# A change to a kernel

A Trainium2 kernel in Tile. Each change is traced through the code before it is run; then its result is given, and at the end why.

## The inputs

The reference program's inputs, by name, type and shape:

~~~text
x: float32 [128, 128, 128, 1]
L0_tok_w1: float32 [8, 8, 1, 64]
L0_tok_g1: float32 [64]
L0_tok_b1: float32 [64]
L0_tok_m1: float32 [64]
L0_tok_v1: float32 [64]
L0_tok_w2: float32 [4, 4, 64, 256]
L0_tok_g2: float32 [256]
L0_tok_b2: float32 [256]
L0_tok_m2: float32 [256]
L0_tok_v2: float32 [256]
L0_attn_Wq: float32 [256, 256]
L0_attn_Wk: float32 [256, 256]
L0_attn_Wv: float32 [256, 256]
L0_attn_w_mlp: float32 [32]
L0_attn_b_mlp: float32 [1]
L0_ffn_norm_w: float32 [256]
L0_ffn_router_w: float32 [4, 256]
L0_ffn_router_b: float32 [4]
L0_ffn_qkv_w: float32 [4, 192, 64]
L0_ffn_proj_w: float32 [4, 64, 64]
L0_ffn_proj_b: float32 [4, 64]
L0_ffn_out_w: float32 [256, 256]
L1_attn_Wq: float32 [256, 256]
L1_attn_bq: float32 [256]
L1_attn_Wk: float32 [256, 256]
L1_attn_bk: float32 [256]
L1_attn_Wv: float32 [256, 256]
L1_attn_bv: float32 [256]
L1_ffn_gate_w: float32 [256, 8]
L1_ffn_gate_b: float32 [8]
L1_ffn_w1: float32 [8, 256, 1024]
L1_ffn_b1: float32 [8, 1024]
L1_ffn_w2: float32 [8, 1024, 256]
L1_ffn_b2: float32 [8, 256]
~~~

## The kernel

This version passes the check below. Parts that the changes do not touch are left out, as marked.

~~~python
from contextlib import ExitStack
import numpy as np
import concourse.bass as bass
import concourse.tile as tile
from concourse import mybir
from concourse.bass_types import dram_disjoint_views
from concourse.masks import make_identity
from concourse._compat import with_exitstack
F32 = mybir.dt.float32
I32 = mybir.dt.int32
AF = mybir.ActivationFunctionType
ALU = mybir.AluOpType
AX = mybir.AxisListType
PSUM = bass.MemoryType.PSUM
DRAM = bass.MemoryType.DRAM
P = 128
B = 128
T = 64
D = 256
LN_EPS = 1e-5
BN_EPS = 1e-3
E, CAP, F = 8, 1280, 1024
# ... lines 23 to 29 left out
        self.ident = const.tile([P, P], F32, name="ident")
        make_identity(nc, self.ident)
        self.nhalf = const.tile([P, T], F32, name="nhalf")
# ... lines 33 to 39 left out
def bcast(ap, axis, n):
    v = ap.unsqueeze(axis)
    shape = list(v.shape)
    shape[axis] = n
    return v.to_broadcast(shape)
def tokenizer(c, x, w1, bn1, w2, bn2):
    tc, nc, h2 = c.tc, c.nc, c.h2
    N = B // 2
    with (
# ... lines 49 to 54 left out
        tc.tile_pool(name="tp2", bufs=3, space=PSUM) as ps2,
    ):
        rows = {}
        def load(r, eng=nc.sync):
            rows[r] = xt = xp.tile([P, 8, B], F32, tag="xt", name="xt")
            eng.dma_start(xt, x[r])
# ... lines 61 to 96 left out
                pa = ps1.tile([P, 4, B], F32, tag="pa", name="pa")
# ... lines 98 to 211 left out
def relu_attention(c, wqkv, wmlp, bmlp):
    tc, nc, h2 = c.tc, c.nc, c.h2
    NB = 16
    NP = NB // 2
    with (
        tc.tile_pool(name="aw", bufs=1) as wp,
        tc.tile_pool(name="an", bufs=2) as np_,
        tc.tile_pool(name="ab", bufs=2) as bp,
        tc.tile_pool(name="aat", bufs=1) as atp,
        tc.tile_pool(name="amv", bufs=3) as mvp,
        tc.tile_pool(name="amg", bufs=5) as mgp,
        tc.tile_pool(name="ama", bufs=3) as map_,
        tc.tile_pool(name="ae", bufs=2) as ep,
        tc.tile_pool(name="aps", bufs=2, space=PSUM) as pss,
        tc.tile_pool(name="apc", bufs=2, space=PSUM) as psc,
        tc.tile_pool(name="apq", bufs=3, space=PSUM) as psq,
        tc.tile_pool(name="apt", bufs=1, space=PSUM) as pst,
    ):
# ... lines 230 to 250 left out
                    self.mv = np_.tile([P, NP, 2], F32, tag="mv", name="mv")
# ... lines 252 to 256 left out
                    self.rs = np_.tile([P, NP], F32, tag="rs", name="rs")
# ... lines 258 to 277 left out
            def transpose(self, i):
                if i == 0:
                    self.xT = bp.tile([P, 2, NP, P], F32, tag="xT", name="xT")
                self.ps["x", i] = pt = psq.tile([P, 2, 2, P], F32, tag="pq", name="pt")
                for fc in range(2):
                    for n in range(2):
                        nc.tensor.transpose(
                            pt[:, fc, n], self.xn[:, 2 * i + n, fc * P : fc * P + P], c.ident
                        )
            def transposed(self, i, vector=False):
                copy = nc.vector.tensor_copy if vector else nc.scalar.copy
                copy(self.xT[:, :, 2 * i : 2 * i + 2], self.ps.pop(("x", i)))
# ... lines 290 to 304 left out
            def values(self, i):
                self.ps["v", i] = pv = psq.tile([P, 2, D], F32, tag="pq", name="pv")
                for j in range(2):
                    for fi in range(2):
                        nc.tensor.matmul(
                            pv[:, j],
                            self.xT[:, fi, 2 * i + j],
                            w[:, fi, 2 * D : 3 * D],
                            start=(fi == 0),
                            stop=(fi == 1),
                        )
# ... lines 316 to 375 left out
            def added(self, i):
                hv = h2[:, self.p0 + 2 * i : self.p0 + 2 * i + 2].rearrange("p n (d g) -> p n d g", g=8)
                pt = self.ps.pop(("h", i))
                nc.vector.tensor_add(hv, hv, pt.rearrange("p n (g d) -> p n d g", d=32))
        class Chunk:
# ... lines 381 to 385 left out
            def begin(self):
                self.sc = pss.tile([P, 8, T], F32, tag="sc", name="sc")
                nc.tensor.matmul(self.sc, c.ident, bcast(self.blk.kb, 1, 8), start=True, stop=False)
# ... lines 389 to 432 left out
            def transpose(self):
                self.pt = pt = pst.tile([P, 8, 64], F32, tag="pt", name="pt")
                rows = c.ident.rearrange("p (a b r) -> p b a r", b=2, r=32)
                for j in range(8):
                    for par in range(2):
                        nc.tensor.matmul(
                            pt[par * 64 : par * 64 + 64, j], self.e[:, j], rows[:, par], start=True, stop=True
                        )
            def transposed(self):
                blk, q0 = self.blk, self.q0
                if q0 == 0:
                    blk.at = atp.tile([P, 64, T], F32, tag="at", name="at")
                nc.scalar.copy(blk.at[:, :, q0 : q0 + 8], self.pt.rearrange("p q c -> p c q"))
        blocks = [Block(b0) for b0 in range(0, B, NB)]
        work = {}
        def at(n, place, *steps):
            work.setdefault((n, place), []).extend(steps)
# ... lines 450 to 608 left out
def expert_attention(c, hd, normw, wr, br, wqkv, wvT, wproj, bproj, wout):
    tc, nc, h2 = c.tc, c.nc, c.h2
    SCALE = float(1.0 / np.sqrt(np.float32(32)))
    NP = B // 2
    NB = 4
    with (
        tc.tile_pool(name="fw", bufs=1) as wp,
        tc.tile_pool(name="fb", bufs=3) as bp,
        tc.tile_pool(name="fn", bufs=2) as np_,
        tc.tile_pool(name="fv", bufs=3) as vp,
        tc.tile_pool(name="fe", bufs=4) as ep,
        tc.tile_pool(name="fps", bufs=2, space=PSUM) as pss,
        tc.tile_pool(name="fpq", bufs=4, space=PSUM) as psq,
    ):
# ... lines 623 to 633 left out
        wv = wp.tile([32, 8, 64], F32, name="wv")
# ... lines 635 to 657 left out
        pb = psq.tile([4, D], F32, tag="pq", name="pb")
        for fc in range(2):
# ... lines 660 to 669 left out
        class Block:
            def __init__(self, p0):
                self.p0, self.gT = p0, gTs[p0 // NB % 3]
            def statistics(self, n0):
                if n0 == 0:
                    self.mv = np_.tile([P, NB, 2], F32, tag="mv", name="mv")
# ... lines 676 to 679 left out
            def factors(self):
                self.rs = rs = np_.tile([P, NB], F32, tag="rs", name="rs")
                self.ra = ra = np_.tile([P, NB], F32, tag="ra", name="ra")
                self.mr = mr = np_.tile([P, NB], F32, tag="mr", name="mr")
                mean, var = self.mv[:, :, 0], self.mv[:, :, 1]
# ... lines 685 to 702 left out
            def transpose(self, fc):
                self.pt = psq.tile([P, NB, P], F32, tag="pq", name="ptx")
                for n in range(NB):
                    nc.tensor.transpose(self.pt[:, n], self.xn[:, n, fc * P : fc * P + P], c.ident)
            def transposed(self, fc):
                if fc == 0:
                    self.xT = bp.tile([P, 2, NB, P], F32, tag="xT", name="xT")
                nc.scalar.activation(self.xT[:, fc], self.pt, AF.Copy, scale=nw[:, fc : fc + 1])
            def logits(self):
                self.pg = pg = psq.tile([P, NB, 4], F32, tag="pq", name="pg")
# ... lines 713 to 728 left out
            def gates(self):
                nc.gpsimd.tensor_mul(self.gate, self.gate, bcast(self.gm, 2, 4))
# ... lines 731 to 733 left out
            def gates_transposed(self):
                nc.scalar.copy(self.gT[0 : 4 * NB, :], self.pgt)
        class Pair:
            def __init__(self, p, blk):
# ... lines 738 to 740 left out
                self.qk = vp.tile([P, 4, 2, 2, P], F32, tag="qk", name="qk", bufs=2)
                self.v = vp.tile([P, 4, 2, D], F32, tag="v", name="v")
            def queries_keys(self, fc):
# ... lines 744 to 754 left out
            def values(self, fc):
# ... lines 756 to 767 left out
                for par in range(2):
                    copy = nc.scalar.copy if fc == 0 else nc.vector.tensor_copy
                    copy(self.v[:, 2 * fc + par], pv[par])
            def scores(self):
# ... lines 772 to 801 left out
            def transposed(self, x):
                e = self.e.pop(x)
                self.pT[x] = pT = ep.tile([P, 2, 4, P], F32, tag="pT", name="pT")
                for h in range(2):
                    pt = psq.tile([P, 4, P], F32, tag="pq", name="pt")
                    for cq in range(4):
                        i = h * 8 + cq * 2
                        nc.tensor.transpose(
                            pt[:, cq, :], e[:, i : i + 2, :].rearrange("p e s -> p (e s)"), c.ident
                        )
                    nc.scalar.copy(pT[:, h], pt)
            def mixed(self):
# ... lines 814 to 828 left out
            def output(self):
                p = self.p
                po = psq.tile([P, D], F32, tag="pq", name="po")
# ... lines 832 to 842 left out
        def at(n, place, f, *a):
            key = (n, place) if n >= 0 else "first"
            work.setdefault(key, []).append(lambda: f(*a))
# ... lines 846 to 867 left out
        with tc.manual_schedule():
# ... lines 869 to 872 left out
            for p in range(NP):
# ... lines 874 to 896 left out
                if old:
                    old.mixed()
                if new:
                    new.values(0)
                    new.values(1)
                if old:
                    old.output()
                do((p, "PE"))
                old, cur = cur, new
            for x in range(2):
                old.transposed(x)
            old.mixed()
# ... lines 909 to 916 stand in the diff
        tc.tile_pool(name="lg", bufs=2) as gp,
        tc.tile_pool(name="lh", bufs=1) as hp,
        tc.tile_pool(name="lpp", bufs=3, space=PSUM) as psp,
        tc.tile_pool(name="lpt", bufs=2, space=PSUM) as pst,
        tc.tile_pool(name="lps", bufs=1, space=PSUM) as pss,
        tc.tile_pool(name="lpo", bufs=2, space=PSUM) as pso,
    ):
        w = wp.tile([P, 2, 2 * D], F32, name="w")
        nc.scalar.dma_start(w, wqk.rearrange("(c p) n -> p c n", p=P))
        wvs = wp.tile([P, 2, D], F32, name="wvs")
        nc.scalar.dma_start(wvs, wv.rearrange("(c p) n -> p c n", p=P))
        bs = wp.tile([P, 2 * D], F32, name="bs")
# ... lines 929 to 941 stand in the diff
            nc.gpsimd.memset(share[hh * 64 : hh * 64 + 64, hh * 64 : hh * 64 + 64], 1.0 / 64)
        class Group:
            def __init__(self, g):
                self.g = g
            def load(self):
                g = self.g
                self.x = gp.tile([P, NG, D], F32, tag="x", name="x", bufs=4)
# ... lines 949 to 966 stand in the diff
                )
            def transpose(self):
                self.xT = xT = gp.tile([P, 2, NG, B], F32, tag="xT", name="xT", bufs=5)
                for fc in range(2):
                    pt = pst.tile([P, NG, B], F32, tag="pt", name="pt")
                    for j in range(NG):
                        nc.tensor.transpose(pt[:, j, :], self.x[:, j, fc * P : fc * P + P], c.ident)
                    nc.scalar.copy(xT[:, fc], pt)
        class Heads:
            def __init__(self, n, groups):
                self.n, self.groups = n, groups
            def begin(self):
# ... lines 979 to 985 stand in the diff
            def queries_keys(self, i):
                self.pq = pq = psp.tile([P, 2 * D], F32, tag="pp", name="pq")
                for fc in range(2):
                    nc.tensor.matmul(pq, self.features(i, fc), w[:, fc], start=(fc == 0), stop=(fc == 1))
            def queries_keys_kept(self, i):
                o = self.qk.rearrange("p s d (t g) -> p (s d) t g", g=8)[:, :, i, :]
                nc.vector.tensor_add(
                    o, self.pq.rearrange("p (d g) -> p d g", g=8), bs.rearrange("p (d g) -> p d g", g=8)
                )
            def values(self, j):
                if j == 0:
                    self.v = hp.tile([P, 32, P], F32, tag="v", name="v")
# ... lines 998 to 1003 left out
                nc.scalar.copy(
                    self.v[:, :, j * 16 : j * 16 + 16].rearrange("p d (t g) -> p d t g", g=8),
                    pv.rearrange("p t (d g) -> p d t g", g=8),
                )
            def values_transposed(self, k):
                if k == 0:
                    self.vT = hp.tile([P, 32, B], F32, tag="vT", name="vT")
# ... lines 1011 to 1019 stand in the diff
                    nc.vector.tensor_max(self.m, self.q[:, 0:8], self.q[:, 8:16])
                elif n < 3:
                    nc.vector.tensor_max(self.m, self.m, self.q[:, 8 * n + 8 : 8 * n + 16])
# ... lines 1023 to 1028 stand in the diff
                self.mc = hp.tile([P, 1], F32, tag="mc", name="mc")
                self.dg = hp.tile([P, P], F32, tag="dg", name="dg")
                nc.vector.tensor_reduce(self.mc, pm, AX.X, ALU.max)
                nc.vector.tensor_scalar_mul(self.dg, c.ident, self.mc)
            def spread(self):
                self.pb = pss.tile([P, P], F32, tag="ps", name="pb")
                nc.tensor.matmul(self.pb, ones, self.dg, start=True, stop=True)
            def q_less(self, n):
                x = self.q[:, 8 * n : 8 * n + 8]
                nc.vector.tensor_sub(x, x, bcast(self.pb, 1, 8))
            def q_exp(self, n):
                x = self.q[:, 16 * n : 16 * n + 16]
                nc.scalar.activation(x, x, AF.Exp)
            def k_max(self, hh):
                if hh == 0:
                    self.ks = hp.tile([P, 2, 32], F32, tag="ks", name="ks")
                nc.vector.tensor_reduce(self.ks[:, hh], self.k[:, :, hh * 64 : hh * 64 + 64], AX.X, ALU.max)
            def k_less(self, hh, n):
                x = self.k[:, 16 * n : 16 * n + 16, hh * 64 : hh * 64 + 64]
                nc.gpsimd.tensor_sub(x, x, bcast(self.ks[:, hh, 16 * n : 16 * n + 16], 2, 64))
            def k_exp(self, hh):
                x = self.k[:, :, hh * 64 : hh * 64 + 64]
                nc.scalar.activation(x, x, AF.Exp)
            def k_sum(self, hh):
# ... lines 1053 to 1065 stand in the diff
                        )
            def scores_kept(self):
                self.am = hp.tile([P, 64], F32, tag="am", name="am")
                nc.vector.tensor_copy(self.am, self.pa)
            def scores_sums(self):
                pr = pss.tile([P, 64], F32, tag="ps", name="pr")
                nc.tensor.matmul(pr, share, self.am, start=True, stop=True)
                rq = hp.tile([P, 64], F32, tag="rq", name="rq")
                nc.vector.reciprocal(rq, pr)
                nc.vector.tensor_mul(self.am, self.am, rq)
            def mixed(self, k):
                pool, tag = (psp, "pp") if self.n == 3 and k % 2 else (pso, "po")
                self.po = [pool.tile([P, 8, 64], F32, tag=tag, name="po") for hh in range(2)]
                for d in range(8):
                    for hh in range(2):
                        r = slice(hh * 64, hh * 64 + 64)
                        nc.tensor.matmul(
                            self.po[hh][:, d, :], self.vT[r, 8 * k + d, :], self.am[r, :], start=True, stop=True
                        )
            def added(self, k):
                for hh in range(2):
                    f = hh * 32 + 8 * k
                    o = self.h[:, :, f : f + 8]
                    nc.vector.tensor_add(o, o, self.po[hh].rearrange("p d n -> p n d"))
            def written(self):
                for y in (hx, out):
                    nc.sync.dma_start(y[:, :, self.n * 64 : self.n * 64 + 64], self.h)
# ... lines 1093 to 1164 stand in the diff
                y.statistics(i)
                if i == 3:
                    y.factors()
            if g + 1 < 16:
                y = groups[g + 1]
                y.normal(i)
                if i == 3:
                    y.transpose()
            if i == 3 and g + 5 < 16:
                groups[g + 5].load()
        with tc.manual_schedule():
            for g in range(4):
                groups[g].load()
            for g in range(3):
                for i in range(NG):
                    groups[g].statistics(i)
                groups[g].factors()
                if g == 0:
                    for i in range(NG):
# ... lines 1184 to 1217 stand in the diff
        self.wsum = gp.tile([P, E], F32, name="wsum")
        with c.tc.tile_pool(name="gw", bufs=1, space=PSUM) as gpp:
            pw = gpp.tile([P, E], F32, name="pw")
            for fc in range(2):
                nc.tensor.matmul(pw, self.ones, wgs[:, fc, :], start=(fc == 0), stop=(fc == 1))
            nc.vector.tensor_copy(self.wsum, pw)
        def steps(name, pattern, shape, base=0, rows=0):
            t = gp.tile(shape, F32, name=name)
# ... lines 1226 to 1229 left out
        self.ten = steps("ten", [[-1, E]], [P, E], base=E)
# ... lines 1231 to 1234 left out
        self.before = gp.tile([P, P], F32, name="before")
# ... lines 1236 to 1251 left out
def route(c, k, gfd):
    tc, nc = c.tc, c.nc
    with (
        tc.tile_pool(name="mg", bufs=1) as gp,
        tc.tile_pool(name="mn", bufs=2) as np_,
        tc.tile_pool(name="mgp", bufs=1, space=PSUM) as gpp,
    ):
        def g8(name):
            return gp.tile([P, T, E], F32, name=name)
        def g1(name):
            return gp.tile([P, T], F32, name=name)
        pb, oh, cs, dev, sq = g8("pb"), g8("oh"), g8("cs"), g8("dev"), g8("sq")
        mean, rs, var, m, gf, pos = (g1(n) for n in ("mean", "rs", "var", "m", "gf", "pos"))
        parts = k.sth.rearrange("p t n (s k) -> p t (n s) k", k=3)
        nc.vector.tensor_reduce(mean, parts[:, :, :, 1], AX.X, ALU.add)
        nc.vector.tensor_scalar_mul(mean, mean, 1.0 / 8)
        nc.vector.tensor_sub(dev, parts[:, :, :, 1], bcast(mean, 2, 8))
        nc.vector.tensor_mul(sq, dev, dev)
        nc.vector.tensor_reduce(m, sq, AX.X, ALU.add)
        nc.vector.tensor_reduce(var, parts[:, :, :, 2], AX.X, ALU.add)
        nc.vector.tensor_scalar(m, m, 1.0 / 8, LN_EPS, ALU.mult, ALU.add)
# ... lines 1273 to 1288 stand in the diff
        nc.vector.tensor_sub(pb, pb, bcast(m, 2, E))
        nc.scalar.activation(sq, pb, AF.Exp)
        nc.vector.scalar_tensor_tensor(oh, pb, 0.0, bcast(k.ten, 1, T), ALU.is_ge, ALU.mult)
        nc.vector.tensor_reduce(m, oh, AX.X, ALU.max)
        nc.vector.tensor_tensor(oh, bcast(k.ten, 1, T), bcast(m, 2, E), ALU.is_equal)
        for e in range(E):
            nc.vector.tensor_tensor_scan(cs[:, :, e], k.one, oh[:, :, e], 0.0, ALU.mult, ALU.add)
        pp = gpp.tile([P, 2, E], F32, name="pp")
        nc.tensor.matmul(pp[:, 0], k.before, cs[:, T - 1, :], start=True, stop=True)
        nc.tensor.matmul(pp[:, 1], k.ones, cs[:, T - 1, :], start=True, stop=True)
        nc.vector.tensor_reduce(gf, sq, AX.X, ALU.add)
# ... lines 1300 to 1302 left out
        full = gp.tile([P, NF, E], F32, name="full")
        nblk, end, first = (gp.tile([P, E], F32, name=n) for n in ("nblk", "end", "first"))
        past = gp.tile([P, NBLK, E], F32, name="past")
        be = gp.tile([P, NBLK + 1], F32, name="be")
        nc.vector.tensor_tensor(full, bcast(pp[:, 1], 1, NF), bcast(k.step, 2, E), ALU.is_gt)
        nc.vector.tensor_reduce(nblk, full.rearrange("p n e -> p e n"), AX.X, ALU.add)
# ... lines 1309 to 1317 left out
        at = gp.tile([P, 2, T], F32, name="at")
# ... lines 1319 to 1323 left out
        NQ = 8
        for t0 in range(0, T, T // NQ):
            ts = slice(t0, t0 + T // NQ)
# ... lines 1327 to 1351 left out
def experts(c, hx, gfd, out, w1, w2, b2):
# ... lines 1353 to 1357 left out
    with (
        tc.tile_pool(name="ew", bufs=1) as wp,
        tc.tile_pool(name="ex", bufs=2) as xp,
        tc.tile_pool(name="ept", bufs=2, space=PSUM) as pst,
        tc.tile_pool(name="eph", bufs=3, space=PSUM) as psh,
        tc.tile_pool(name="epo", bufs=3, space=PSUM) as pso,
        ExitStack() as nest,
    ):
        def ring(n, shape, name):
            return [wp.tile(shape, F32, name=f"{name}{i}") for i in range(n)]
# ... lines 1368 to 1375 left out
        class Block:
# ... lines 1377 to 1381 left out
            def load(self):
# ... lines 1383 to 1407 left out
            def moments(self):
                st = xp.tile([P, 2, 6], F32, tag="st", name="st")
                for r in range(2):
                    nc.vector.bn_stats(st[:, r, :], self.g[:, r, :])
                for r in range(2):
                    nc.vector.bn_aggr(self.mv[:, r, :], st[:, r, :])
                rs = self.mv[:, :, 1]
                nc.gpsimd.tensor_scalar_add(rs, rs, LN_EPS)
                nc.gpsimd.tensor_tensor(rs, rs, c.nhalf[:, 0:2], ALU.pow)
# ... lines 1417 to 1426 left out
            def transpose(self):
                pt = pst.tile([P, 2, 2, P], F32, tag="pt", name="pt")
                for r in range(2):
                    for fc in range(2):
                        nc.tensor.transpose(
                            pt[:, fc, r, :], self.xn[:, r, fc * P : fc * P + P], c.ident
                        )
                nc.vector.tensor_copy(self.xt, pt.rearrange("p c r n -> p c (r n)"))
            def hidden(self):
                self.hT = xp.tile([P, 8, BLK], F32, tag="hT", name="hT")
                for f in range(0, 8, 2):
# ... lines 1438 to 1444 left out
                    for j in range(2):
                        nc.scalar.activation(
# ... lines 1447 to 1449 left out
                            bias=self.w1[:, 2 * F + f + j : 2 * F + f + j + 1],
                        )
            def outcome(self):
                y = xp.tile([P, 2, D], F32, tag="y", name="y")
                for r in range(2):
                    po = pso.tile([P, D], F32, tag="po", name="po")
# ... lines 1456 to 1510 left out
def vit_tower(ctx: ExitStack, tc: tile.TileContext, a, out):
    const = ctx.enter_context(tc.tile_pool(name="const", bufs=1))
    dram = ctx.enter_context(tc.tile_pool(name="dram", bufs=1, space=DRAM))
    c = Ctx(tc, const)
    hd = dram.tile([B, T, D], F32, name="hd")
    hx = dram.tile([B, T, D], F32, name="hx")
    gfd = dram.tile([B * T, 1], F32, name="gfd")
    with tc.tile_pool(name="stream", bufs=1) as sp:
        c.h2 = sp.tile([P, B // 2, D], F32, name="h2")
        tokenizer(c, a["x"], a["w1"], a["bn1"], a["w2"], a["bn2"])
        relu_attention(c, a["wqkv0"], a["wmlp"], a["bmlp"])
        expert_attention(
            c, hd, a["normw"], a["wr"], a["br"], a["wqkvf"], a["wvf"], a["wproj"], a["bproj"], a["wout"]
        )
# ... lines 1525 to 1531 stand in the diff
    o = {}
    x = i["x"].reshape(B // 2, 2, 16, 8, 8, 2, 8)
    x = x.transpose(2, 5, 3, 6, 4, 1, 0).reshape(16, 2, 64, 8, B)
    ev, od = x[:, :, :, 0::2], x[:, :, :, 1::2]
    x = [np.concatenate(y, axis=2) for y in ((ev[:, 0], od[:, 0]), (od[:, 1], ev[:, 1]))]
    o["x"] = np.concatenate(x, axis=1)
    o["w1"] = i["L0_tok_w1"].reshape(64, 64)
    o["bn1"] = np.stack([i[f"L0_tok_{k}1"] for k in "gbmv"], axis=1)
    w2 = i["L0_tok_w2"].reshape(4, 4, 64, 8, 2, 8, 2).transpose(0, 1, 2, 4, 6, 3, 5).reshape(4, 4, 64, D)
    o["w2"] = np.stack([w2[:, 1::-1], w2[:, 3:1:-1]]).reshape(2, 4, P, D)
    bn2 = np.stack([i[f"L0_tok_{k}2"] for k in "gbmv"], axis=0)
    o["bn2"] = bn2.reshape(4, 8, 2, 8, 2).transpose(1, 3, 0, 2, 4).reshape(64, 4, 4)
    q, k, v = (i[f"L0_attn_W{n}"].T for n in "qkv")
    v = v.reshape(D, 32, 8).transpose(0, 2, 1).reshape(D, D)
    o["wqkv0"] = np.concatenate([q, k, v], axis=1)
    o["wmlp"] = i["L0_attn_w_mlp"].reshape(32, 1)
    o["bmlp"] = i["L0_attn_b_mlp"]
    o["normw"] = i["L0_ffn_norm_w"].reshape(2, P).T
    o["wr"] = i["L0_ffn_router_w"].T
    o["br"] = i["L0_ffn_router_b"]
    w = i["L0_ffn_qkv_w"].reshape(4, 3, 64, 64)
    o["wqkvf"] = w[:, :2].transpose(3, 1, 0, 2).reshape(64, 512)
    o["wvf"] = w[:, 2].reshape(8, 32, 64).transpose(1, 0, 2)
    o["wproj"] = i["L0_ffn_proj_w"].reshape(4, 64, 2, 32).transpose(3, 0, 2, 1).reshape(32, 8, 64)
    o["bproj"] = i["L0_ffn_proj_b"].T
    o["wout"] = i["L0_ffn_out_w"].T
    q, k, v = (i[f"L1_attn_W{n}"].T.reshape(D, 8, 32).transpose(0, 2, 1).reshape(D, D) for n in "qkv")
    o["wqk1"], o["wv1"] = np.concatenate([q, k], axis=1), v
# ... lines 1560 to 1565 stand in the diff
    o["we2"] = i["L1_ffn_w2"].reshape(8, 8, P, D).transpose(0, 2, 1, 3).reshape(8, P, 8 * D)
    o["be2"] = i["L1_ffn_b2"]
    return {k: np.ascontiguousarray(v) for k, v in o.items()}
def kernel(**inputs):
    import concourse.bacc as bacc
    from concourse.bass_utils import run_bass_kernel_spmd
    nc = bacc.Bacc("TRN2", target_bir_lowering=False, num_devices=1)
# ... lines 1573 to 1577 left out
    out = nc.dram_tensor("out", (B, T, D), F32, kind="ExternalOutput").ap()
# ... lines 1579 to 1582 left out
~~~

## The check

Each version is built for the chip and then run in the instruction-level simulator with its race detector on. The run must end, and the outputs must be finite and agree with the reference within bounds. A version can fail by a data race, a semaphore race, a deadlock, NaN or inf, wrong values, a read of memory that it has not written, or a refusal by the build. The simulator fills memory that was never written with NaN and refuses most reads of bytes that still belong to an earlier tile. Tile gives a tile its slot at its first write; tiles of one tag take their slots in the order in which the code first writes them, while other ready work may be reordered; a deadlock over slots is found when the kernel is built.

## Change 1, to the kernel above

~~~diff
--- before.py
+++ after.py
@@ -909,8 +909,9 @@
             do((NP, "ACT"))
             old.output()
         assert not work
-def linear_attention(c, hd, hx, out, lgs, sth, wqk, bqk, wv, bv, wgb):
+def linear_attention(c, hd, hx, out, k, wqk, bqk, wv, bv, wvT, bvT, wgd):
     tc, nc = c.tc, c.nc
+    lgs, sth = k.lgs, k.sth
     NG = 4
     with (
         tc.tile_pool(name="lw", bufs=1) as wp,
@@ -929,13 +930,28 @@
         nc.scalar.dma_start(bs, bqk.partition_broadcast(P))
         bvs = wp.tile([P, 32], F32, name="bvs")
         nc.scalar.dma_start(bvs, bv)
-        wgs = wp.tile([P, 4, 32], F32, name="wgs")
-        nc.gpsimd.memset(wgs, 0.0)
-        for j in range(2):
-            r = slice(j * 64, j * 64 + 64)
-            nc.scalar.dma_start(wgs[r, :, j * E : j * E + E], wgb.rearrange("(p f) e -> f p e", f=64))
-        ones = wp.tile([P, P], F32, name="ones")
-        nc.gpsimd.memset(ones, 1.0)
+        wm = wp.tile([P, 2, 8, 9, E], F32, name="wm")
+        ub = wp.tile([P, 4, E], F32, name="ub")
+        tmp = hp.tile([P, 32 * P], F32, tag="v", name="tmp")
+        nc.sync.dma_start(tmp[0:32, 0 : 8 * D], wvT)
+        nc.sync.dma_start(tmp[0:32, 8 * D : 8 * D + P], bvT)
+        nc.sync.dma_start(tmp[0:32, 9 * D : 9 * D + 64], wgd)
+        wgd = tmp[0:32, 9 * D : 9 * D + 64]
+        for fc in range(2):
+            pw = pst.tile([P, 8, 8, E], F32, tag="pt", name="pw")
+            for g in range(8):
+                o = g * D + fc * P
+                nc.tensor.matmul(pw[:, g].rearrange("p h e -> p (h e)"), tmp[0:32, o : o + P], wgd, start=True, stop=True)
+            nc.vector.tensor_copy(wm[:, fc, :, 0:8].rearrange("p h e g -> p g h e"), pw)
+            nc.vector.tensor_copy(wm[:, fc, :, 8], bcast(k.wgs[:, fc], 1, 8))
+        pw = pso.tile([P, 4, 2, E], F32, tag="po", name="pw")
+        nc.tensor.matmul(
+            pw.rearrange("p n h e -> p (n h e)"), tmp[0:32, 8 * D : 8 * D + P], wgd, start=True, stop=True
+        )
+        for hh in range(2):
+            r = slice(hh * 64, hh * 64 + 64)
+            nc.vector.tensor_copy(ub[r], pw[r, :, hh])
+        ones = k.ones
         share = wp.tile([P, P], F32, name="share")
         nc.gpsimd.memset(share, 0.0)
         for hh in range(2):
@@ -949,18 +965,20 @@
                 nc.sync.dma_start(self.x, hd[:, g * NG : g * NG + NG, :])
             def statistics(self, j):
                 if j == 0:
-                    self.mv = gp.tile([P, NG, 2], F32, tag="mv", name="mv", bufs=4)
+                    self.mv = k.mvs[:, self.g * NG : self.g * NG + NG, :]
                     self.rs = gp.tile([P, NG], F32, tag="rs", name="rs", bufs=4)
+                    self.sd = gp.tile([P, NG], F32, tag="sd", name="sd", bufs=8)
                     self.nb = gp.tile([P, NG], F32, tag="nb", name="nb", bufs=4)
                 st = gp.tile([P, 6], F32, tag="st", name="st")
                 nc.vector.bn_stats(st, self.x[:, j, :])
                 nc.vector.bn_aggr(self.mv[:, j, :], st)
             def factors(self):
                 mean, var = self.mv[:, :, 0], self.mv[:, :, 1]
-                nc.gpsimd.tensor_scalar_add(self.rs, var, LN_EPS)
-                nc.gpsimd.tensor_tensor(self.rs, self.rs, c.nhalf[:, 0:NG], ALU.pow)
+                nc.gpsimd.tensor_scalar_add(self.sd, var, LN_EPS)
+                nc.gpsimd.tensor_tensor(self.rs, self.sd, c.nhalf[:, 0:NG], ALU.pow)
                 nc.gpsimd.tensor_mul(self.nb, mean, self.rs)
                 nc.gpsimd.tensor_sub(self.nb, c.zero[:, 0:NG], self.nb)
+                nc.gpsimd.tensor_mul(self.sd, self.sd, self.rs)
             def normal(self, j):
                 nc.scalar.activation(
                     self.x[:, j], self.x[:, j], AF.Identity, bias=self.nb[:, j : j + 1], scale=self.rs[:, j : j + 1]
@@ -979,7 +997,11 @@
                 self.qk = hp.tile([P, 2, 32, P], F32, tag="qk", name="qk", bufs=2)
                 self.q, self.k = self.qk[:, 0], self.qk[:, 1]
             def load(self):
-                self.h = hp.tile([P, T, 64], F32, tag="h", name="h", bufs=2)
+                if self.n == 3:
+                    h = hp.tile([P, 2, 32, P], F32, tag="qk", name="h3", bufs=2)
+                    self.h = h[:, 0].rearrange("p d n -> p (d n)").rearrange("p (t f) -> p t f", f=64)
+                else:
+                    self.h = hp.tile([P, T, 64], F32, tag="h", name="h")
                 nc.sync.dma_start(self.h, hd[:, :, self.n * 64 : self.n * 64 + 64])
             def features(self, i, fc):
                 return self.groups[i // NG].xT[:, fc, i % NG, :]
@@ -1011,9 +1033,63 @@
                 pt = pst.tile([P, 4, B], F32, tag="pt", name="pt")
                 for j in range(4):
                     nc.tensor.transpose(pt[:, j, :], self.v[:, 4 * k + j, :], c.ident)
+                if self.n == 3 and k % 3 < 2:
+                    nc.vector.tensor_add(self.vT[:, 4 * k : 4 * k + 4], pt, bcast(bvs[:, 4 * k : 4 * k + 4], 2, B))
+                    return
                 for j in range(4):
                     d = 4 * k + j
                     nc.scalar.activation(self.vT[:, d, :], pt[:, j, :], AF.Identity, bias=bvs[:, d : d + 1])
+            def gates(self, q):
+                if q == 0:
+                    self.u = hp.tile([P, E, P], F32, tag="u", name="u", bufs=2)
+                g = self.groups[q]
+                pu = pso.tile([P, NG, 9, E], F32, tag="po", name="pu")
+                for j in range(NG):
+                    for fc in range(2):
+                        nc.tensor.matmul(
+                            pu[:, j].rearrange("p o e -> p (o e)"),
+                            g.xT[:, fc, j, :],
+                            wm[:, fc, 2 * self.n + q // 2].rearrange("p o e -> p (o e)"),
+                            start=(fc == 0),
+                            stop=(fc == 1),
+                        )
+                nc.scalar.copy(
+                    self.u.rearrange("p e (t g) -> p e t g", g=8)[:, :, q * NG : q * NG + NG],
+                    pu[:, :, 0:8].rearrange("p t e g -> p e t g"),
+                )
+                o = lgs[:, :, g.g * NG : g.g * NG + NG].rearrange("p e t -> p t e")
+                if self.n == 0:
+                    nc.vector.tensor_mul(o, pu[:, :, 8], bcast(g.sd, 2, E))
+                else:
+                    b = gp.tile([P, NG, E], F32, tag="b", name="b")
+                    nc.vector.tensor_mul(b, pu[:, :, 8], bcast(g.sd, 2, E))
+                    nc.vector.tensor_add(o, o, b)
+            def gates_transposed(self, k):
+                if k == 0:
+                    self.uT = hp.tile([P, E, B], F32, tag="uT", name="uT")
+                pt = pst.tile([P, 4, B], F32, tag="pt", name="pt")
+                for j in range(4):
+                    nc.tensor.transpose(pt[:, j, :], self.u[:, 4 * k + j, :], c.ident)
+                if self.n == 3:
+                    nc.vector.tensor_add(
+                        self.uT[:, 4 * k : 4 * k + 4], pt, bcast(ub[:, 3, 4 * k : 4 * k + 4], 2, B)
+                    )
+                    return
+                for j in range(4):
+                    e = 4 * k + j
+                    nc.scalar.activation(
+                        self.uT[:, e, :], pt[:, j, :], AF.Identity, bias=ub[:, self.n, e : e + 1]
+                    )
+            def gates_mixed(self):
+                self.pg = pss.tile([P, E, T], F32, tag="ps", name="pg")
+                for e in range(E):
+                    for hh in range(2):
+                        r = slice(hh * 64, hh * 64 + 64)
+                        nc.tensor.matmul(
+                            self.pg[:, e, :], self.uT[r, e, :], self.am[r, :], start=(hh == 0), stop=(hh == 1)
+                        )
+            def gates_added(self):
+                nc.vector.tensor_add(lgs, lgs, self.pg)
             def largest(self, n):
                 if n == 0:
                     self.m = hp.tile([P, 8, P], F32, tag="m", name="m")
@@ -1023,6 +1099,39 @@
                 else:
                     for s in (4, 2, 1):
                         nc.vector.tensor_max(self.m[:, 0:s], self.m[:, 0:s], self.m[:, s : 2 * s])
+            def largest_of(self, hh):
+                r = slice(hh * 64, hh * 64 + 64)
+                if hh == 0:
+                    self.m = hp.tile([P, 8, P], F32, tag="m", name="m")
+                m = self.m.rearrange("p s n -> p (s n)")[:, hh * 512 : hh * 512 + 512]
+                m = m.rearrange("p (s n) -> p s n", n=64)
+                self.mh = m
+                nc.vector.tensor_max(m, self.q[:, 0:8, r], self.q[:, 8:16, r])
+                for s in (16, 24):
+                    nc.vector.tensor_max(m, m, self.q[:, s : s + 8, r])
+                for s in (4, 2, 1):
+                    nc.vector.tensor_max(m[:, 0:s], m[:, 0:s], m[:, s : 2 * s])
+            def maximum_of(self, hh):
+                pool, tag = (pss, "ps") if hh else (pst, "pt")
+                pm = pool.tile([64, P], F32, tag=tag, name="pm")
+                nc.tensor.transpose(pm, self.mh[:, 0, :], c.ident)
+                self.mc = hp.tile([P, 1], F32, tag="mc", name="mc")
+                self.dg = hp.tile([P, P], F32, tag="dg", name="dg")
+                nc.vector.tensor_reduce(self.mc[0:64], pm, AX.X, ALU.max)
+                nc.vector.tensor_scalar_mul(self.dg[0:64, 0:64], c.ident[0:64, 0:64], self.mc[0:64])
+            def spread_of(self, hh):
+                pool, tag = (pss, "ps") if hh else (pst, "pt")
+                self.pb = pool.tile([P, 64], F32, tag=tag, name="pb")
+                nc.tensor.matmul(self.pb, ones[0:64], self.dg[0:64, 0:64], start=True, stop=True)
+            def q_less_of(self, hh, n):
+                x = self.q[:, 16 * n : 16 * n + 16, hh * 64 : hh * 64 + 64]
+                nc.vector.tensor_sub(x, x, bcast(self.pb, 1, 16))
+            def q_exp_of(self, hh, n):
+                x = self.q[:, 16 * n : 16 * n + 16, hh * 64 : hh * 64 + 64]
+                nc.scalar.activation(x, x, AF.Exp)
+            def k_exp_of(self, hh, n):
+                x = self.k[:, 16 * n : 16 * n + 16, hh * 64 : hh * 64 + 64]
+                nc.scalar.activation(x, x, AF.Exp)
             def maximum(self):
                 pm = pss.tile([P, P], F32, tag="ps", name="pm")
                 nc.tensor.transpose(pm, self.m[:, 0, :], c.ident)
@@ -1053,13 +1162,14 @@
                 nc.vector.tensor_reduce(self.ks[:, hh], self.k[:, :, hh * 64 : hh * 64 + 64], AX.X, ALU.add)
                 nc.vector.reciprocal(self.ks[:, hh], self.ks[:, hh])
             def k_over_sum(self, hh, n):
-                eng = nc.vector if self.n == 3 and hh == 1 else nc.gpsimd
+                eng = nc.vector if (hh, n) == (1, 0) else nc.gpsimd
                 x = self.k[:, 16 * n : 16 * n + 16, hh * 64 : hh * 64 + 64]
                 eng.tensor_mul(x, x, bcast(self.ks[:, hh, 16 * n : 16 * n + 16], 2, 64))
-            def scores(self):
-                self.pa = pss.tile([P, 64], F32, tag="ps", name="pa")
+            def scores(self, heads=(0, 1)):
+                if 0 in heads:
+                    self.pa = pss.tile([P, 64], F32, tag="ps", name="pa")
                 for d in range(32):
-                    for hh in range(2):
+                    for hh in heads:
                         r = slice(hh * 64, hh * 64 + 64)
                         nc.tensor.matmul(
                             self.pa[r, :], self.k[:, d, r], self.q[:, d, r], start=(d == 0), stop=(d == 31)
@@ -1093,72 +1203,113 @@
             def moments(self, n0, n):
                 for i in range(n0, n0 + n):
                     nc.vector.bn_stats(sth[:, i, self.n, :], self.h[:, i, :])
-            def transposed(self, k):
-                pt = pst.tile([P, 4, B], F32, tag="pt", name="pt")
-                for j in range(4):
-                    t = 8 * k + 2 * j
-                    nc.tensor.transpose(
-                        pt[:, j, :], self.h[:, t : t + 2, :].rearrange("p t f -> p (t f)"), c.ident
-                    )
-                hT = hp.tile([P, 4, B], F32, tag=f"hT{k % 4}", name="hT")
-                nc.scalar.copy(hT, pt)
-                if k % 4 == 0:
-                    self.hT = []
-                self.hT.append(hT)
-            def gates(self, x):
-                self.pg = pso.tile([P, 4, B], F32, tag="po", name="pg")
-                for s in range(4):
-                    nc.tensor.matmul(
-                        self.pg[s * 32 : s * 32 + 32].rearrange("p j b -> p (j b)"),
-                        wgs[:, self.n, :],
-                        self.hT[s].rearrange("p j b -> p (j b)"),
-                        start=True,
-                        stop=True,
-                    )
-            def gates_added(self, x):
-                if self.n == 0:
-                    nc.vector.tensor_copy(lgs[:, x], self.pg)
-                else:
-                    nc.vector.tensor_add(lgs[:, x], lgs[:, x], self.pg)
         groups = [Group(g) for g in range(16)]
         heads = [Heads(n, groups[4 * n : 4 * n + 4]) for n in range(4)]
         work = {}
         def at(n, i, f, *a):
             work.setdefault((n, i), []).append(lambda: f(*a))
-        for n, x in enumerate(heads):
+        for n, x in enumerate(heads[0:3]):
             m = n + 1
-            for i in range(3):
-                at(m, i // 2, x.largest, i)
-            at(m, 1, x.largest, 3)
-            at(m, 2, x.maximum)
-            at(m, 2, x.k_max, 0)
-            at(m, 3, x.spread)
-            at(m, 3, x.k_max, 1)
+            if n > 0:
+                y = heads[n - 1]
+                for i in range(4):
+                    at(n + i // 2, (15, 15, 0, 1)[i], y.moments, 16 * i, 16)
+            at(m, 3, x.load)
             for i in range(4):
-                at(m, 3 + i // 2, x.k_less, i // 2, i % 2)
-                at(m, 4 + i // 2, x.q_less, i)
+                at(m, 2 + i // 2, x.largest, i)
+            at(m, 4, x.maximum)
+            at(m, 4, x.k_max, 0)
+            at(m, 5, x.k_less, 0, 0)
+            at(m, 5, x.k_less, 0, 1)
+            at(m, 5, x.spread)
+            at(m, 5, x.k_max, 1)
+            at(m, 6, x.k_less, 1, 0)
+            at(m, 6, x.k_less, 1, 1)
+            for i in range(4):
+                at(m, (5, 6, 6, 7)[i], x.q_less, i)
             for hh in range(2):
-                at(m, 5 + hh, x.k_exp, hh)
-                at(m, 6 + hh, x.q_exp, hh)
-                at(m, 6 + hh, x.k_sum, hh)
-                at(m, 7 + hh, x.k_over_sum, hh, 0)
-                at(m, 7 + hh, x.k_over_sum, hh, 1)
-            for k, i in enumerate((0, 0, 1, 1, 2, 3, 4, 5)):
-                at(m, i + (4 if n == 3 else 0), x.values_transposed, k)
+                at(m, 6 + hh, x.k_exp, hh)
+                at(m, 7 + hh, x.q_exp, hh)
+                at(m, 7 + hh, x.k_sum, hh)
+                at(m, 8 + hh, x.k_over_sum, hh, 1)
+                at(m, 8 + hh, x.k_over_sum, hh, 0)
+            for i, t in enumerate((0, 0, 1, 1, 2, 3, 4, 5)):
+                at(m, t, x.values_transposed, i)
+            for i in range(2):
+                at(m, 8 + i, x.gates_transposed, i)
             at(m, 10, x.scores)
+            if m == 3:
+                at(m, 10, heads[3].k_max, 0)
             at(m, 10, x.scores_kept)
             at(m, 11, x.scores_sums)
-            for k in range(4):
-                at(m, 11 + k, x.mixed, k)
-                at(m, 12 + k, x.added, k)
+            for i in range(4):
+                at(m, 11 + i, x.mixed, i)
+                at(m, 12 + i, x.added, i)
+            at(m, 12, x.gates_mixed)
+            at(m, 13, x.gates_added)
             at(m, 15, x.written)
-            for k in range(8):
-                at(m + 1, 1 + k, x.transposed, k)
-            for k in range(4):
-                at(m + 1, 8 + k, x.moments, 16 * k, 16)
-            for k in range(2):
-                at(m + 1, 4 + 4 * k, x.gates, k)
-                at(m + 1, 5 + 4 * k, x.gates_added, k)
+        x = heads[3]
+        at(3, 9, x.largest_of, 0)
+        at(3, 11, x.load)
+        at(3, 11, x.maximum_of, 0)
+        at(3, 12, x.spread_of, 0)
+        for i in range(2):
+            at(3, 11, x.k_less, 0, i)
+            at(3, 12 + i, x.q_less_of, 0, i)
+            at(3, 13, x.k_exp_of, 0, i)
+            at(3, 14, x.q_exp_of, 0, i)
+            at(3, 15, x.k_over_sum, 0, i)
+        at(3, 14, x.k_sum, 0)
+        for n, x in enumerate(heads):
+            for q in range(4):
+                at(n, (1, 5, 9, 15)[q], x.gates, q)
+        def last():
+            x, y = heads[3], heads[2]
+            x.k_max(1)
+            x.values(0)
+            x.k_less(1, 0)
+            x.k_less(1, 1)
+            x.largest_of(1)
+            x.values(1)
+            x.values(2)
+            x.k_exp_of(1, 0)
+            x.maximum_of(1)
+            x.values(3)
+            x.k_exp_of(1, 1)
+            x.spread_of(1)
+            x.q_less_of(1, 0)
+            x.values(4)
+            x.q_exp_of(1, 0)
+            x.q_less_of(1, 1)
+            x.k_sum(1)
+            x.values(5)
+            x.q_exp_of(1, 1)
+            x.k_over_sum(1, 1)
+            x.k_over_sum(1, 0)
+            x.values(6)
+            y.moments(0, 16)
+            x.scores((0,))
+            x.values(7)
+            y.moments(16, 8)
+            x.scores((1,))
+            x.scores_kept()
+            x.gates_transposed(0)
+            x.scores_sums()
+            x.gates_transposed(1)
+            for k_ in range(8):
+                x.values_transposed(k_)
+            x.gates_mixed()
+            x.mixed(0)
+            x.gates_added()
+            y.moments(24, 8)
+            for k_ in range(4):
+                x.added(k_)
+                if k_ < 3:
+                    x.mixed(k_ + 1)
+                    y.moments(32 + 8 * k_, 8)
+            x.written()
+            y.moments(56, 8)
+            x.moments(0, 64)
         def prepare(g, i):
             if g + 3 < 16:
                 y = groups[g + 3]
@@ -1184,34 +1335,27 @@
                         groups[0].normal(i)
                     groups[0].transpose()
             groups[4].load()
-            for n in range(6):
-                x = heads[n] if n < 4 else None
-                if x:
-                    x.begin()
+            for n, x in enumerate(heads):
+                x.begin()
                 for i in range(16):
-                    if x:
-                        x.queries_keys(i)
-                        prepare(4 * n + i // NG, i % NG)
-                        if i == 8:
-                            x.load()
+                    x.queries_keys(i)
+                    prepare(4 * n + i // NG, i % NG)
                     for step in work.pop((n, i), ()):
                         step()
-                    if x:
-                        x.queries_keys_kept(i)
-                        if n < 3 and i in (6, 7, 8, 10, 11, 12, 14, 15):
-                            x.values((6, 7, 8, 10, 11, 12, 14, 15).index(i))
-                    elif n == 4 and i < 4:
-                        heads[3].values(2 * i)
-                        heads[3].values(2 * i + 1)
+                    x.queries_keys_kept(i)
+                    if n < 3 and i in (6, 7, 8, 10, 11, 12, 14, 15):
+                        x.values((6, 7, 8, 10, 11, 12, 14, 15).index(i))
+            last()
         assert not work
 class Routing:
     def __init__(self, c, gp, wg, bg):
         nc = c.nc
-        self.lgs = gp.tile([P, 2, 4, B], F32, name="lgs")
+        self.lgs = gp.tile([P, E, T], F32, name="lgs")
+        self.mvs = gp.tile([P, T, 2], F32, name="mvs")
         self.sth = gp.tile([P, T, 4, 6], F32, name="sth")
         self.bgs = gp.tile([P, E], F32, name="bgs")
         nc.sync.dma_start(self.bgs, bg.partition_broadcast(P))
-        wgs = gp.tile([P, 2, E], F32, name="wgs")
+        self.wgs = wgs = gp.tile([P, 2, E], F32, name="wgs")
         nc.sync.dma_start(wgs, wg.rearrange("(c p) e -> p c e", p=P))
         self.ones = gp.tile([P, P], F32, name="ones")
         nc.gpsimd.memset(self.ones, 1.0)
@@ -1273,16 +1417,9 @@
         nc.vector.tensor_scalar_mul(var, var, 1.0 / D)
         nc.vector.tensor_add(var, var, m)
         inverse_root(c, var, rs, m)
-        pl = gpp.tile([P, 2, 4, 4, 32], F32, name="pl")
-        for x in range(2):
-            for j in range(4):
-                nc.tensor.transpose(pl[:, x, j].rearrange("p s n -> p (s n)"), k.lgs[:, x, j, :], c.ident)
+        nc.vector.tensor_sub(mean, mean, k.mvs[:, :, 0])
         nc.vector.tensor_mul(dev, bcast(k.wsum, 1, T), bcast(mean, 2, E))
-        for x in range(2):
-            ts = slice(x * 32, x * 32 + 32)
-            o, i = (y[:, ts, :].rearrange("p (s j n) e -> p j s (n e)", s=4, j=4) for y in (pb, dev))
-            for j in range(4):
-                nc.vector.tensor_sub(o[:, j], pl[:, x, j, :, 0 : 2 * E], i[:, j])
+        nc.vector.tensor_sub(pb, k.lgs.rearrange("p e t -> p t e"), dev)
         nc.vector.tensor_mul(pb, pb, bcast(rs, 2, E))
         nc.vector.tensor_add(pb, pb, bcast(k.bgs, 1, T))
         nc.vector.tensor_reduce(m, pb, AX.X, ALU.max)
@@ -1525,7 +1662,9 @@
     c.tables(ctx.enter_context(tc.tile_pool(name="tables", bufs=1)))
     with tc.tile_pool(name="gate", bufs=1) as gp:
         k = Routing(c, gp, a["wg"], a["bg"])
-        linear_attention(c, hd, hx, out, k.lgs, k.sth, a["wqk1"], a["bqk1"], a["wv1"], a["bv1"], a["wg"])
+        linear_attention(
+            c, hd, hx, out, k, a["wqk1"], a["bqk1"], a["wv1"], a["bv1"], a["wvT1"], a["bvT1"], a["wgd"]
+        )
         route(c, k, gfd)
     experts(c, hx, gfd, out, a["we1"], a["we2"], a["be2"])
 def layout(**i):
@@ -1560,6 +1699,9 @@
     q, k = (i[f"L1_attn_b{n}"].reshape(8, 32).T.reshape(D) for n in "qk")
     o["bqk1"] = np.concatenate([q, k])
     o["bv1"] = np.tile(i["L1_attn_bv"].reshape(8, 32), (16, 1))
+    o["wvT1"] = i["L1_attn_Wv"].reshape(8, 32, D).transpose(1, 0, 2).reshape(32, 8 * D)
+    o["bvT1"] = o["bv1"].T
+    o["wgd"] = i["L1_ffn_gate_w"].reshape(8, 32, E).transpose(1, 0, 2).reshape(32, 8 * E)
     o["wg"], o["bg"] = i["L1_ffn_gate_w"], i["L1_ffn_gate_b"]
     w = i["L1_ffn_w1"].reshape(8, 2, P, F).transpose(0, 2, 1, 3).reshape(8, P, 2 * F)
     o["we1"] = np.concatenate([w, i["L1_ffn_b1"].reshape(8, 8, P).transpose(0, 2, 1)], axis=2)
~~~

### Trace

1. Hunks, in order.
   - Signature: `k` replaces `lgs, sth`, and `wvT, bvT, wgd` are added.
   - Setup: `wgs` and the local `ones` go. `wm` and `ub` come, plus staging tile `tmp` on tag "v", PSUM tiles `pw` on "pt" and "po", and `ones = k.ones`.
   - `Group`: `mv` becomes a slice of `k.mvs`; `sd` (bufs=8) is added.
   - `Heads.load`: "h" drops to one slot; head 3 takes a "qk" slot.
   - New `gates`, `gates_transposed`, `gates_mixed`, `gates_added`: tags "u", "uT", "b", "po", "pt", "ps", and tile `lgs`.
   - `*_of` methods handle half a head; `scores` takes `heads`; `k_over_sum` changes engine.
   - Old `transposed`/`gates` are removed; the work table is rewritten; `last()` is added.
   - `Routing`: `lgs` becomes `[P, E, T]`; `mvs` is added; `wgs` is kept.
   - `route`: the logit transposes go; `mean` is reduced by `k.mvs`.
   - Call site and `layout`: three new inputs.

2. Setup operands. `tmp` is 4096 floats per partition and the DMAs fill columns 0 to 2368 of partitions 0:32. Column 8*256 = 2048 holds `bvT` (128 wide) and 9*256 = 2304 holds `wgd` (64 wide), so there is no overlap. Each matmul has K=32 and both operands start at partition 0. `pw` is 8*64 = 512 floats, exactly one bank. The "v" slot is next claimed by head 0's `values(0)` at (0,6), after `tmp` is read. This closes.

3. Does the axis order of `wm` fit? The copy writes `wm[:, fc, :, 0:8].rearrange("p h e g -> p g h e")` from `pw` as [g, h, e], so `wm` is [h, e, g], with slot 8 holding `wgs` over e. `pu[:, :, 0:8]` is read as "p t e g" and `pu[:, :, 8]` as e. These agree. `2 * self.n + q // 2` gives head 0 for n=0, q=0 and head 7 for n=3, q=3. This closes.

4. Slots. "qk" order is head 0, 1, 2, 3, then h3. h3 needs head 2's slot, and `at(3, 11, x.load)` follows head 2's `scores` at (3,10). "h" with one slot: head 0's last `moments` is at (2,1) and head 1 loads at (2,3); head 1's last is at (3,1) and head 2 loads at (3,3). "xT" has 5 slots: group 4n+4 is transposed at (n,15), while group 4n+5 waits until (n+1,3), after `gates` of group 4n at (n,1). "po": at (m,12) the order is `added(0)` then `mixed(1)`, and at (m,15) `added(3)` precedes `gates(3)`. No cycle appears in these.

5. Who writes `lgs` before its first read? The allocation is `self.lgs = gp.tile([P, E, T], F32, name="lgs")`. Its writers in the printed lines are `gates` and `gates_added`. `gates` takes `g = self.groups[q]` and `o = lgs[:, :, g.g * NG : g.g * NG + NG]`. `groups` of head n is `groups[4 * n : 4 * n + 4]`, so head n touches token columns 16n to 16n+15.
   - Head 0, q=0: columns 0:4, plain write by `nc.vector.tensor_mul(o, ...)`.
   - Head 0, q=1 and q=2 at (0,5) and (0,9): columns 4:8 and 8:12.
   - Head 0, q=3 at (0,15): columns 12:16. Columns 16:64 remain untouched.

6. Head 1, q=0, at (1,1): g.g = 4, so `o` is columns 16:20. The branch is `else`: `b` is written, then `nc.vector.tensor_add(o, o, b)` reads columns 16:20. Could head 0's `gates_added` have filled them? It runs at `at(m, 13, ...)` with m=1, which is later, and it is itself `nc.vector.tensor_add(lgs, lgs, self.pg)`, a read of all 64 columns. It cannot initialise them.

7. Could another line initialise `lgs`? The old code wrote whole `lgs[:, x]` with `tensor_copy` at n == 0 for both x, so it needed no clear. The diff adds no memset of `lgs` beside its new shape. Parts of `Routing` are left out and unchanged; no printed line clears it. With no printed clear, the read at (1,1) meets bytes never written under that tile. The "gate" pool opens after the "stream" pool that held `h2` has closed, so those bytes may also belong to an earlier tile. Either way it is a read of unwritten memory.

8. Head 2's columns 32:48 and head 3's 48:64 are also unwritten when head 0's `gates_added` reads the whole tile at (1,13). The `n == 0` test suited the old layout, in which head 0 contributed to every token; here each head's `gates` supplies only its own 16 tokens.

9. `gates_mixed` at (1,12). For each e, two matmuls write `self.pg[:, e, :]`, one with operands on partitions 0:64 and one on 64:128. These are different row tiles into one bank and the same quadrants. The Trainium skill's PSUM page says different row tiles may not access one bank at the same time, and that this measured as a collision. `mixed` keeps separate `self.po[hh]` tiles for this very pair. This is a second, later hazard: (1,12) follows (1,1).

10. Half-head methods. `largest_of(0)` at (3,9) reads query columns 0:64, written by tokens 0 to 7, already kept. `dg[0:64, 0:64]` and `mc[0:64]` are written before `spread_of` reads them. "m" is free, since head 2's `maximum` was at (3,4). `scores((0,))` creates `pa` and `scores((1,))` writes its other 64 partitions. These close.

11. `route`. `sd` is (var+eps)*rs, the root, so `pu[:, :, 8] * sd` restores the centred logits; subtracting `mvs` mean from `mean` gives the remaining shift. The algebra holds. `mvs` is filled for all 16 groups through `statistics`.

12. Weighing. The read of `lgs[:, :, 16:20]` at (1,1) comes on every schedule, since no printed instruction ever gives those columns a plain write. The row-tile conflict in `gates_mixed` is later. The NaN that unwritten memory holds would be a consequence of the same read. The forecast is a failure by reading memory that was never written.

Verdict before the run: it reads memory that it has not written, or goes out of bounds (chance of passing: 4 in 100).

### Result

The version read memory that it had not written, or went out of bounds.

~~~text
RuntimeError: Attempt to read data for sbuf tensor lgs_24852 (id: 2044) accessed memory that's potentially conflicting with
  - h2_75 (line 1656, id: 9)
~~~

## Trying a fix

Steps 5 to 7 found this: `lgs_24852`, id 2044, is the tile that head 1's add reads at (1,1), and `h2_75`, id 9, line 1656, is the earlier stream tile whose bytes those unwritten columns still are. Clearing `lgs` whole supplies a zero start for both kinds of add.

~~~diff
--- before.py
+++ after.py
@@ -1352,4 +1352,5 @@
         nc = c.nc
         self.lgs = gp.tile([P, E, T], F32, name="lgs")
+        nc.gpsimd.memset(self.lgs, 0.0)
         self.mvs = gp.tile([P, T, 2], F32, name="mvs")
         self.sth = gp.tile([P, T, 4, 6], F32, name="sth")
~~~

The memset writes all 512 floats per partition, so every later add reads zeros or real sums, while head 0's plain writes cover their own 16 columns before any whole-tile add. It adds one instruction and no space. What remains is a fault that the first one hid, chiefly the two row tiles of `gates_mixed` in one bank, or an error in the half-head values. A pass is more likely than not. Chance of passing: 82 in 100.

The patched version failed with a data race.

~~~text
PsumBankConflict: PSUM bank conflict (core 0): PE WRITE(pg_25844) and the earlier PE WRITE(pg_25844) both use PSUM bank 5, partitions 0-31, and nothing orders them: the earlier instruction is PE instruction #15703 and engine PE is only synchronized with PE instructions through #15680. PSUM collision: two Tensor Engine matmuls from different row tiles (stationary operands at SBUF partitions 0 and 64, tiling mode 64x128) write the same PSUM bank quadrant (partitions 0-127 and 0-127) without ordering. The PE array runs different row tiles of one tiling mode concurrently; on trn2 this is NRT error 1004 (PSUM_COLLISION) at 4 or more fp32 columns per matmul and silently wrong sums at 1-2 columns. Order the two with a semaphore wait, or put them on different banks. (neuron-cc's scheduler fences such pairs, in a pass concourse does not run; Tile serializes the accesses to each PSUM bank.)
[cut]
~~~

### A second try, on top of the first

The first fault is gone: the unwritten read of `lgs` no longer stops the run, and the fault of step 9 now shows. In `gates_mixed`, `self.uT[r, e, :]` starts at partition 0 for `hh` 0 and at 64 for `hh` 1, and both matmuls write `self.pg[:, e, :]`, the tile `pg_25844` in bank 5. PE instruction #15703 is the earlier PE write of the pair, while PE is synchronised with itself only through #15680. The end of the message is cut. The halves need two banks and a sum afterwards. The four PSUM pools hold 3 + 2 + 1 + 2 = 8 banks, so no new one can be opened. Tag "po" is busy with `mixed`, but "pt" has two slots and no transpose between (m,12) and (m,13). `mixed` already separates its halves.

~~~diff
--- before.py
+++ after.py
@@ -1082,13 +1082,16 @@
                     )
             def gates_mixed(self):
-                self.pg = pss.tile([P, E, T], F32, tag="ps", name="pg")
+                self.pg = [
+                    pool.tile([P, E, T], F32, tag=tag, name="pg") for pool, tag in ((pss, "ps"), (pst, "pt"))
+                ]
                 for e in range(E):
                     for hh in range(2):
                         r = slice(hh * 64, hh * 64 + 64)
                         nc.tensor.matmul(
-                            self.pg[:, e, :], self.uT[r, e, :], self.am[r, :], start=(hh == 0), stop=(hh == 1)
+                            self.pg[hh][:, e, :], self.uT[r, e, :], self.am[r, :], start=True, stop=True
                         )
             def gates_added(self):
-                nc.vector.tensor_add(lgs, lgs, self.pg)
+                for hh in range(2):
+                    nc.vector.tensor_add(lgs, lgs, self.pg[hh])
             def largest(self, n):
                 if n == 0:
~~~

Each bank now takes writes from one row tile only, and two adds restore the sum over both halves. The risk is the shared "pt" tag. At (3,12) `spread_of(0)` needs the second of its two slots, which the read of `pm` at (3,11) has freed. In `last()` only `mixed(0)`, on "po", comes before `gates_added`. No wait cycle follows. A later fault in values or in the tail may still be hidden, but a pass is likely. Chance of passing: 86 in 100.

The patched version passed the check.

The run confirms both repairs together: `lgs` is read without fault, and each row tile of `gates_mixed` has its own bank. The patched version was not run on a chip. It cures both faults and keeps the change, but gives up a "pt" slot until `gates_added` and spends an extra add. "The halves need two banks" is too strong: one matmul over all 128 partitions of `self.uT` and `self.am` forms the same sum in one bank.

## Why change 1 failed

The rule that decides the first fault comes from the check's description: most reads of bytes that still belong to an earlier tile are refused. In the old kernel head 0's `tensor_copy(lgs[:, x], self.pg)` for both x wrote the whole tile before any add. The message names no instruction; the (1,1) add is the likely reader, the earliest in the scheduled order.

The rule for the second fault comes from the Trainium skill's page on PSUM, which the second message repeats: TensorE writes from different row tiles of one tiling mode may not meet unordered in one bank and quadrant. Tile adds nothing to queue order there. The old `gates` used one row tile per bank, with its operands on all 128 partitions.

A chip would be harmed: by the code, the gate logits of tokens 16 to 63 would accumulate onto `h2` leftovers, and the two row tiles could collide in `pg`'s bank. Not run on a chip.

The trace in hindsight. Steps 5 and 6 decided the first fault, and they hold. Step 7 rested on left-out lines of `Routing`; the first message settles that doubt, and `h2` is the tile that step 7 named.

Step 9 decided the second fault, and it holds: the first run did not reach it, and the second reported it once `lgs` was cleared. The patched version takes the cure that step 9 saw in `mixed`, a PSUM tile for each half.

Two slips change nothing. Step 2 says that the DMAs fill columns 0 to 2368 of `tmp`, but columns 2176 to 2303 get no write; no matmul reads them. In step 10, `spread_of` reads only `dg`, while `mc` is read inside `maximum_of`.

To carry over. When an accumulator's layout changes so that the first contributor writes only its own slice, check that every element has a plain write or a clear before the first read-modify-write. A hazard found later in the trace still needs its own repair, since the first failure only hides it.
